# A change to a kernel

A Trainium2 kernel in raw Bass. Each change is traced through the code before it is run; then its result is given, and at the end why.

## The inputs

From the reference program:

~~~python
kernel_name = 'mk_gnn_resnorm_d4_gnn_r32_20a787'
~~~

The reference program's inputs, by name, type and shape:

~~~text
x: float32 [6250, 64]
src: int32 [100000]
dst: int32 [100000]
edge_attr_32: float32 [100000, 32]
edge_type_2: int32 [100000]
L0_gnn_relation_emb: float32 [2, 64]
L0_gnn_att_w: float32 [128, 1]
L0_gnn_att_b: float32 [1]
L0_gnn_W_w: float32 [64, 64]
L0_gnn_W_b: float32 [64]
L1_gnn_W_std: float32 [64, 64]
L1_gnn_a_src_std: float32 [64]
L1_gnn_a_dst_std: float32 [64]
L1_gnn_b_std: float32 [64]
L1_gnn_W_skip: float32 [128, 64]
L1_gnn_a_src_skip: float32 [64]
L1_gnn_a_dst_skip: float32 [64]
L1_gnn_b_skip: float32 [64]
L2_gnn_Wq: float32 [64, 64]
L2_gnn_bq: float32 [64]
L2_gnn_Wk: float32 [64, 64]
L2_gnn_bk: float32 [64]
L2_gnn_Wf: float32 [64, 64]
L2_gnn_bf: float32 [64]
L3_gnn_Wq: float32 [3, 64, 64]
L3_gnn_Wk: float32 [3, 64, 64]
L3_gnn_Wv: float32 [3, 64, 64]
L3_gnn_Wo: float32 [3, 64, 64]
L3_gnn_We: float32 [3, 32, 4]
L3_gnn_Wem: float32 [3, 160, 32]
L3_gnn_bem: float32 [3, 32]
L3_gnn_gn: float32 [3, 64]
L3_gnn_bn: float32 [3, 64]
L3_gnn_ge: float32 [3, 32]
L3_gnn_be: float32 [3, 32]
~~~

## The kernel

This version passes the check below. Parts that the changes do not touch are left out, as marked.

~~~python
from contextlib import ExitStack, contextmanager
import math
import numpy as np
import concourse.bass as bass
from concourse import mybir
# ... lines 6 to 11 stand in the diff
P = 128
N, E, D, DE, NH = 6250, 100000, 64, 32, 4
C = -(-N // P)
NP = P * C
K = 28
CHUNKS = 28
KT = K * CHUNKS
EP = P * KT
LOOPS = CHUNKS // 2
BIG = 1.0e30
REP = 4
# ... lines 23 to 26 left out
class Link:
    def __init__(self, eng, sem, base=0):
        self.eng, self.sem, self.base, self.n = eng, sem, base, 0
    def __call__(self, ins):
        self.n += 1
        ins.then_inc(self.sem, 1)
        self.eng.wait_ge(self.sem, self.base + self.n)
def scratch(nc, name, shape, dtype=F32):
    return nc.sbuf_tensor(f"{name}_{nc.next_id()}", shape, dtype)
# ... lines 36 to 74 left out
    def sbuf(self, name, shape, dtype=F32):
        return self.ctx.enter_context(scratch(self.nc, name, shape, dtype))
# ... lines 77 to 95 left out
def node_rows(dram):
    return dram.rearrange("(c p) w -> p c w", p=P)
def table_rows(dram):
    return dram.rearrange("(p c) w -> p c w", p=P)
def edge_rows(dram):
    return dram[0:EP, :].rearrange("(p k) w -> p k w", p=P)
# ... lines 102 to 105 left out
def bc(ap, n):
    return ap.unsqueeze(len(ap.shape)).to_broadcast([*ap.shape, n])
def mid(ap, n):
    return ap.unsqueeze(1).to_broadcast([ap.shape[0], n, ap.shape[1]])
def flat(ap):
    return ap.rearrange("p a b -> p (a b)")
MASK_ROWS = 16
# ... lines 113 to 118 left out
    return (work, later), (halves, dict(pairs=[P, 2, K, P]))
def start(nc, g, a):
    with phase(nc) as ph:
        tables, hots = start_tiles()
        work, later = ph.shared("work", *tables)
        halves, pairs = ph.shared("hots", *hots)
# ... lines 125 to 130 stand in the diff
def prepare(nc, g, a, ph, banks, tiles, halves, b_rows):
    s = ph.signals("dst_loaded loaded hist_done dve_link pool_link pe_done zeros_set zeroed b_zeroed acc_zeroed ready "
                   "first_rows firsts_ready keys_set keys_turned keys_stored", "onehot_ready onehot_used", prefix="start_")
# ... lines 134 to 146 left out
    zeros = ph.sbuf("zeros", [P, 1568])
# ... lines 148 to 150 left out
    sums = ph.sbuf("sums", [P, 4, C])
    bnd = ph.sbuf("bnd", [P, 8])
    set_i = ph.sbuf("set_i", [P, STEPS, PICKED], I32)
# ... lines 154 to 164 stand in the diff
    def _(sp):
# ... lines 166 to 181 stand in the diff
        act.dma_start(g.d_b64[0:EP, :].rearrange("(p k) w -> p (k w)", p=P).rearrange("p (r x) -> p r x", x=1568),
                      mid(zeros[:], KT * D // 1568)).then_inc(s["b_zeroed"], 16)
        for r in range(REP):
            act.dma_start(g.d_acc[r][0:2 * NP, :].rearrange("(p k) w -> p (k w)", p=P)
                          .rearrange("p (r x) -> p r x", x=1568),
                          mid(zeros[:], 2 * C * D // 1568)).then_inc(s["acc_zeroed"], 16)
            act.dma_start(g.d_acc[r][2 * NP:, :], zeros[:, 0:D]).then_inc(s["acc_zeroed"], 16)
        act.dma_start(g.d_b1[0:EP, :].rearrange("(p k) w -> p (k w)", p=P), zeros[:, 0:KT]).then_inc(s["zeroed"], 16)
        n = 1
        for d in (g.d_b1, g.d_b64, g.d_b96):
            act.dma_start(d[EP:EP + 2 * K, :], zeros[0:2 * K, 0:d.shape[1]]).then_inc(s["zeroed"], 16)
# ... lines 193 to 207 left out
        gp.iota(kpos, [[1, KT]], base=0, channel_multiplier=KT).then_inc(s["pool_link"], 1)
# ... lines 209 to 214 left out
    def _(v):
        link = Link(v, s["dve_link"])
# ... lines 217 to 249 left out
        nc.vector.tensor_copy(sums[:, 0], count[:]).then_inc(s["ready"], 1)
# ... lines 251 to 276 left out
        for part, ids in enumerate((hi_f, lo_f)):
# ... lines 278 to 282 left out
        link(nc.vector.tensor_scalar(set_i[:], set_i[:], 8, None, ALU.logical_shift_right))
        link(nc.vector.tensor_scalar(set_f[:], set_i[:], float(SET), None, ALU.mult))
        link(nc.vector.scalar_tensor_tensor(g.in_set[:], picked[:, 0], 1.0 / P, set_f[:], ALU.mult, ALU.subtract))
# ... lines 286 to 292 stand in the diff
        link(nc.vector.tensor_scalar(g.cut[:], g.same[:, 0:KT], -1.0, BIG, ALU.add, ALU.mult))
        link(nc.vector.tensor_tensor(work[:], dst_f[:, 2:KT + 2], dst_f[:, 1:KT + 1], ALU.is_equal))
# ... lines 295 to 304 left out
        nc.vector.tensor_scalar(bnd[:, 5:6], bnd[:, 4:5], -1.0, BIG, ALU.add, ALU.mult).then_inc(s["ready"], 1)
# ... lines 306 to 310 left out
    def _(pe):
# ... lines 312 to 315 left out
        with pe.Fori(0, LOOPS) as t:
            for b in range(2):
                pe.wait_ge(s["onehot_ready"][b], t + 1)
                for k in range(K):
                    mm = nc.tensor.matmul(ps_hist[:, 0:C], lo_hot[:, b, :, k], hi_hot[:, b, :, k],
                                          start=False, stop=False)
                mm.then_inc(s["onehot_used"][b], 1)
        nc.tensor.matmul(ps_hist[:, 0:C], zero_hot[:], zero_hot[:, 0:C],
                         start=False, stop=True).then_inc(s["hist_done"], 1)
        pe.wait_ge(s["ready"], 1)
# ... lines 326 to 332 stand in the diff
                         start=True, stop=True)
        nc.tensor.matmul(ps_w[:, 0:2], gat_wT[:, 0:2 * D], gat_a[:, 0:2], start=True, stop=True)
# ... lines 335 to 337 left out
def layer0_edges(nc, g, a, ph, banks, tiles, ready):
    BANK = 8
    SG = [(k, min(k + BANK, K)) for k in range(0, K, BANK)]
    KG = [(k, k + 4) for k in range(0, K, 4)]
# ... lines 342 to 346 left out
    b_rows, pairs, earlier, sums = (tiles[n] for n in "b_rows pairs earlier sums".split())
    b_f = ph.sbuf("b_f", [P, 2, D, K])
# ... lines 349 to 353 left out
    relw = ph.sbuf("relw", [P, 4, D])
    att_b = ph.sbuf("att_b", [P, 1])
    prod = ph.sbuf("prod", [P, C, D])
    rel_prod = ph.sbuf("rel_prod", [P, D])
    rel = ph.sbuf("rel", [P, 2])
    dot = ph.sbuf("dot", [P, C])
    prime = ph.sbuf("prime", [1, 2 * REP])
# ... lines 361 to 364 left out
    LINKS = 6
    @block.sync
    def _(sp):
# ... lines 368 to 370 left out
        with sp.Fori(0, LOOPS) as t:
            for b in range(2):
                cols = bass.ds((2 * t + b) * K, K)
                sp.wait_ge(s["b_turned"], 2 * t + b + 1)
                sp.dma_start(b_rows[:, 1 - b], edge_rows_after(g.d_b64, K)[:, cols, :]).then_inc(s["b_loaded"][1 - b], 16)
    @block.vector
    def _(v):
        nc.vector.memset(ps_same[0][:, 0:MASK_ROWS * K], 0.0)
        nc.vector.memset(mask_rows(ps_same[1])[:, :, 0:1], 0.0).then_inc(s["zeros_set"], 1)
        nc.vector.tensor_scalar(spare[:], g.pcol[:], float(2 * NP), None, ALU.add).then_inc(s["spread_link"], 1)
# ... lines 381 to 387 stand in the diff
            pre(nc.vector.tensor_reduce(rel[:, ty:ty + 1], rel_prod[:], AX.X, ALU.add))
            pre(nc.vector.tensor_tensor(rel[:, ty:ty + 1], rel[:, ty:ty + 1], att_b[:], ALU.add))
            nc.vector.tensor_scalar(g.attention[:, ty], dot[:], rel[:, ty:ty + 1], -1.0,
# ... lines 391 to 395 left out
        with v.Fori(0, LOOPS) as t:
            for b in range(2):
                chunk = 2 * t + b
                link = Link(v, s["dve_link"], chunk * LINKS)
                cols = bass.ds(chunk * K, K)
# ... lines 401 to 410 left out
                first = b_f[:, b, :, 0]
                link(nc.vector.scalar_tensor_tensor(first, g.seed[:, 0:D], g.same[:, bass.ds(chunk * K, 1)], first,
                                                    ALU.mult, ALU.add))
                for f0, f1 in SPREAD:
                    part = flat(b_f[:, b, f0:f1, :])
# ... lines 416 to 432 left out
                nc.vector.tensor_copy(idx[:, b], idx_f[:]).then_inc(s["idx_ready"][b], 1)
# ... lines 434 to 483 left out
    def _(gp):
# ... lines 485 to 508 left out
        for r in range(REP):
            for b in range(2):
                gp.wait_ge(added[b][r], 16 * (PER * LOOPS + 1))
        gp.wait_ge(s["x_spread"], 16 * C)
# ... lines 513 to 524 stand in the diff
    H = NH if kind == "multi" else 1
    R = D + 2 * H
# ... lines 527 to 540 stand in the diff
    return nc.vector.tensor_copy(out[:, width:width + heads], maxima)
def edges(nc, g, ph, banks, rows, tiles, ready, kind, a=None, update=False, clear=None):
    H = NH if kind == "multi" else 1
    FZ = D + H
    R = FZ + H
    table = {"gat": g.d_t66, "dot": g.d_t128, "multi": g.d_t160 if update else g.d_t128}[kind]
    TW = table.shape[1]
# ... lines 548 to 550 left out
    BW = spread.shape[1]
    seed0 = D + 1 if kind == "gat" else 0
    states = g.d_e72 if kind == "multi" else g.d_e66
    multi = kind == "multi"
# ... lines 555 to 558 left out
    PARTS = BW // MR
    PW = MR
    HF = D // H
    if multi:
        FR = HF // 2
        SCANS = [(h * HF + f, h * HF + f + FR, h * FR) for h in range(H) for f in range(0, HF, FR)]
    else:
        FR = FZ // 2 + 1
        SCANS = [(0, FR, 0), (FR, FZ, 0)]
    FA = SCANS[len(SCANS) // 2 - 1][1]
    LINES = [(k, k + K // 4) for k in range(0, K, K // 4)]
    X = COLS.get(kind, 0)
    KG = K - X
# ... lines 572 to 580 stand in the diff
    idx = ph.sbuf("idx", [P, 2, K], I32)
    given = ph.sbuf("given", [P, FZ])
    maxima = ph.sbuf("maxima", [P, H, K + 1])
    logits = ph.sbuf("logits", [P, H, K])
# ... lines 585 to 603 stand in the diff
    weights = ps_w[:, 0:H * K].rearrange("p (h k) -> p h k", k=K)
    keep_z = ps_w[:, H * K:2 * H * K].rearrange("p (h k) -> p h k", k=K)
    keep = flat(ps_keep)[:, 0:(H * FR if multi else FR) * K].rearrange("p (f k) -> p f k", k=K)
# ... lines 607 to 610 left out
    em_rows, em_out = (tiles[n] for n in ("em_rows", "em_out")) if multi else (None, None)
# ... lines 612 to 622 left out
    def step_keys(n):
        return g.d_key[bass.ds((n - 1) * X * P, X * P)].partition_broadcast(P)
    @block.sync
    def _(sp):
        if multi:
            sp.dma_start(w_cat[:], a["w_cat"]).then_inc(s["loaded"], 16)
            if not update:
                sp.dma_start(g.d_em[EP:EP + K, :], g.d_edge[0:K, :]).then_inc(s["em_stored"][1], 16)
            if update:
# ... lines 632 to 640 stand in the diff
        for c in range(2):
            if c:
                sp.wait_ge(s["b_turned"], c)
            sp.dma_start(b_rows[:], edge_rows(spread)[:, c * K:c * K + K, :]).then_inc(s["b_loaded"], 16)
        def one(t, b, more):
            chunk = 2 * t + b
            cols = bass.ds(chunk * K, K)
            if multi:
                if update:
                    sp.wait_ge(s["e_stored"][b], 16 * (t + 1))
                sp.sem_inc(s["sp_steps"], 1)
                sp.dma_start(e_rows[:, b], edge_rows(g.d_edge)[:, cols, :]).then_inc(s["e_loaded"][b], 16)
            sp.wait_ge(s["b_turned"], chunk + 2)
            sp.dma_start(b_rows[:], edge_rows_after(spread, 2 * K)[:, cols, :]).then_inc(s["b_loaded"], 16)
            if update:
                sp.sem_inc(s["sp_steps"], 1)
                sp.wait_ge(s["norm_filled"], chunk + 1)
# ... lines 658 to 667 stand in the diff
        pairs(sp, one)
        if multi and not update:
            sp.wait_ge(s["em_stored"][1], 16)
        if update:
            sp.wait_ge(s["em_loaded"][0], 16 * (CHUNKS + 1))
        if kind == "dot" or clear is not None:
            for b in range(2):
                sp.wait_ge(s["e_stored"][b], 16 * LOOPS)
# ... lines 676 to 695 left out
    def _(act):
# ... lines 697 to 702 left out
        def save_product(chunk, cols):
# ... lines 704 to 713 left out
            act.wait_ge(s["em_copied"], chunk + 2)
            act.dma_start(edge_rows(g.d_em)[:, cols, :], em_out[:]).then_inc(s["em_stored"][0], 16)
# ... lines 716 to 723 stand in the diff
            act.dma_start(prime[0:1, 4:5], g.d_x[0:1, 0:1]).then_inc(s["em_stored"][0], 16)
        act.wait_ge(s["state_init"], 1)
# ... lines 726 to 731 left out
        def one(t, b, more):
            chunk = 2 * t + b
            cols = bass.ds(chunk * K, K)
# ... lines 735 to 739 left out
            if update:
# ... lines 741 to 747 left out
                act.wait_ge(s["e_ready"][b], t + 1)
                act.dma_start(edge_rows(g.d_edge)[:, cols, :], e_rows[:, b]).then_inc(s["e_stored"][b], 16)
            if update:
                act.wait_ge(s["spread_done"], (PARTS + 1) * (chunk + 2))
# ... lines 752 to 757 stand in the diff
                nc.scalar.activation(keep_z[:, :, 1:], factors[:, 0, :, 1:], ACT.Exp)
            nc.scalar.activation(first_f[:], factors[:, 0, :, 0], ACT.Exp).then_inc(s["exps_done"], 1)
# ... lines 760 to 779 stand in the diff
            act.wait_ge(s["em_stored"][0], 16 * (CHUNKS + 1))
# ... lines 781 to 797 stand in the diff
            with pe.Fori(0, LOOPS - 1) as t:
                for b in range(2):
                    columns(2 * t + b + AHEAD + 3, 1 - b)
        def join_tails():
            pe.wait_ge(s["tails_wide"], 1)
            nc.tensor.transpose(ps_t[0:FZ, 0:P], g.tail[:, 0:FZ], g.ident[:])
            nc.tensor.transpose(ps_t[0:FZ, P:2 * P], wide[:], g.ident[:]).then_inc(s["tails_turned"], 1)
            pe.wait_ge(s["tails_joined"], 1)
            nc.tensor.transpose(ps_b[:, 0:FZ], sm[:, 0:P], g.ident[0:FZ, 0:FZ])
            nc.tensor.transpose(ps_b[:, FZ:2 * FZ], mx[:, 0:P], g.ident[0:FZ, 0:FZ]).then_inc(s["tails_given"], 1)
# ... lines 808 to 811 left out
        def turn(n, b):
            for half, (q0, q1) in enumerate(HALVES):
                if half:
                    pe.wait_ge(s["e_copied"], 2 * n + 1)
                for q in range(q0, q1):
                    mm = nc.tensor.transpose(ps_eT[:, (q - q0) * P:(q - q0 + 1) * P],
                                             e_columns(b, q), g.ident[:])
                mm.then_inc(s["e_turned"], 1)
        def sums(chunk, b, round_):
# ... lines 821 to 826 left out
            for i, (q0, q1) in enumerate(HALVES):
                mm = nc.tensor.matmul(ps_em[:, i, 0:(q1 - q0) * P], g.ident[:], em_rows[:, 0, 4 * q0:4 * q1, :],
# ... lines 829 to 831 left out
            for i, (q0, q1) in enumerate(HALVES):
                mm = nc.tensor.matmul(ps_em[:, i, 0:(q1 - q0) * P], g.ident[:], rows[:, b, 4 * q0:4 * q1, 0:DE],
                                      start=False, stop=True)
            mm.then_inc(s["pre_ready"], 1)
        with pe.Fori(0, LOOPS) as t:
            for b in range(2):
                chunk = 2 * t + b
                if update:
                    sums(chunk, b, t)
                    pe.wait_ge(s["e_ready"][b], t + 1)
                else:
                    pe.wait_ge(s["e_loaded"][b], 16 * (t + 1))
                turn(chunk, b)
                pe.wait_ge(s["em_copied"], chunk + 1)
                for i, q0, q1 in THIRDS:
                    for q in range(q0, q1):
                        if q % 4 == 0:
                            pe.wait_ge(s["e_copied"], 2 * chunk + q // 4 + 1)
                        mm = nc.tensor.matmul(ps_both[:, i, (q - q0) * (16 + P):(q - q0 + 1) * (16 + P)], e_T[:, q, :], w_cat[:],
# ... lines 851 to 886 stand in the diff
            nc.vector.memset(zeros[:], 0.0).then_inc(s["zeros_set"], 1)
        nc.vector.memset(maxima[:], -BIG)
        nc.vector.memset(values[:, 1], 0.0)
# ... lines 890 to 893 left out
        for b in range(2):
            v.sem_inc(s["states_turned"], 1)
# ... lines 896 to 900 left out
        def spread_part(chunk, b, start, i, before):
            if i == 0:
                v.wait_ge(s["b_turned"], chunk + 1)
                first = b_f[:, b, :, 0]
# ... lines 905 to 908 left out
            part = flat(b_f[:, b, i * PW:(i + 1) * PW, :])
            mask = ps_same[:, 0:PW * K]
            nc.vector.tensor_tensor_scan(part, mask, part, 0.0, ALU.mult, ALU.add).then_inc(s["spread_done"], 1)
# ... lines 912 to 919 stand in the diff
            G, B, V = rows[:, b], b_f[:, b].rearrange("p f k -> p k f"), values[:, b]
            cut_c = g.cut[:, bass.ds(chunk * K, K)]
# ... lines 922 to 924 left out
            v.wait_ge(s["gathered"][b], 16 * (KG * (t + 1) - (X * AHEAD if b == 0 else 0)))
            nc.vector.tensor_copy(idx[:, b], g.src[:, bass.ds((chunk + 2) * K, K)]).then_inc(s["idx_ready"][b], 1)
# ... lines 927 to 945 left out
                nc.vector.tensor_tensor(e, norm, mid(gs[:, 1], K), ALU.add).then_inc(s["e_ready"][b], 1)
# ... lines 947 to 966 left out
            for h in range(H):
                last = nc.vector.tensor_tensor_scan(maxima[:, h, 1:], cut_c, logits[:, h], maxima[:, h, 0:1],
# ... lines 969 to 972 left out
            nc.vector.tensor_tensor(factors[:, 0], factors[:, 0], maxima[:, :, 1:], ALU.subtract).then_inc(s["logits_done"], 1)
# ... lines 974 to 977 left out
            v.wait_ge(s["states_turned"], chunk + 1)
# ... lines 979 to 981 left out
            nc.vector.tensor_copy(V[:, D:FZ, :], weights)
            nc.vector.tensor_tensor(V[:, 0:D, :].rearrange("p (h d) k -> p h d k", h=H),
# ... lines 984 to 989 stand in the diff
                                    bc(first_f[:], HF), ALU.mult)
            link(nc.vector.tensor_tensor(given[:, D:FZ], before[:, D:FZ], first_f[:], ALU.mult))
            v.wait_ge(s["rows_used"][b], t + 2)
# ... lines 993 to 997 left out
            for f0, f1, m in SCANS:
                last = nc.vector.tensor_tensor_scan(flat(V[:, f0:f1, :]), flat(keep[:, m:m + f1 - f0, :]),
                                                    flat(V[:, f0:f1, :]), 0.0, ALU.mult, ALU.add)
                if f1 == FA:
                    last.then_inc(s["states_half"], 1)
# ... lines 1003 to 1011 stand in the diff
        nc.vector.memset(sm[:, 0:1], 0.0)
        nc.vector.tensor_copy(g.tail[:, 0:R], values[:, 1, :, K - 1])
        widen_maxima(nc, wide, values[:, 1, FZ:R, K - 1], D, H).then_inc(s["tails_wide"], 1)
        link = Link(v, s["join_link"])
        v.wait_ge(s["tails_wide"], 1)
        v.wait_ge(s["tails_turned"], 1)
# ... lines 1018 to 1021 left out
        nc.vector.tensor_tensor(fac[:, 0], fac[:, 0], mx[:, 1:], ALU.subtract).then_inc(s["tails_shifted"], 1)
        v.wait_ge(s["tails_exp"], 1)
        link(nc.vector.tensor_tensor(fac[:, 1], fac[:, 1], ps_t[0:FZ, 0:P], ALU.mult))
# ... lines 1025 to 1038 stand in the diff
                  rows_T=[width + (1 if extra else 0), 2, GC, P])
    return turned, tiles
def nodes(nc, g, ph, banks, turned, tiles, kind, rows=None, bias=None, gelu=False, renew=False, w_o=None, h_norm=None, copy=None,
          store=None,
          width=D, weights=None, from_sbuf=False, extra=False, out_w=0, out=None, tables=(),
          spread=None, seed=None):
    H = NH if kind == "multi" else 1
    FZ = D + H
    R = FZ + H
    states = g.d_e72 if kind == "multi" else g.d_e66
    gat, multi, summing = kind == "gat", kind == "multi", kind == "sum"
# ... lines 1050 to 1053 left out
    PARTS, BUFS = 2 * REP, PART_BUFS
    if mix:
        order = [("mix", 0)]
# ... lines 1057 to 1059 left out
        order = [("project", j) for j in range(NG)]
    if not out_w:
        order = [o for o in order if o[0] == "mix"]
    place = {o: i for i, o in enumerate(order)}
    per = 512 // out_w if out_w else GC
    pieces = [(k, min(k + per, GC)) for k in range(0, GC, per)]
    NB = len(pieces)
    kin = width + (1 if extra else 0)
    groups = GROUPS
    loads = [x for x in (w_o, h_norm, bias, None if from_sbuf else weights) if x is not None]
# ... lines 1070 to 1074 left out
    agg, part, st, own, tmp = (tiles[n] for n in "agg part st own tmp".split())
# ... lines 1076 to 1081 left out
    gs = ph.sbuf("gs", [P, 2, D])
# ... lines 1083 to 1090 left out
    ps_turn, ps_mix, ps_out = (banks[:, 1], banks[:, 2]), banks[:, 3], banks[:, 4:4 + NB]
# ... lines 1092 to 1094 left out
    def _(sp):
# ... lines 1096 to 1101 left out
        def load_sums(j):
            for ty in range(2):
                for r in range(REP):
                    sums = table_rows(g.d_acc[r][ty * NP:(ty + 1) * NP, :])[:, slice(*groups[j]), :]
                    sp.dma_start(part[:, j % BUFS, ty, r, :].rearrange("p (c f) -> p c f", f=D),
                                 sums).then_inc(s[f"collected{j}"], 16)
# ... lines 1108 to 1110 left out
        for j, (c0, c1) in enumerate(groups if store is not None else ()):
            sp.wait_ge(s["normed"], 2 * j + 2)
            sp.dma_start(node_rows(store)[:, c0:c1, :], g.x[:, c0:c1, :]).then_inc(s["stored"], 16)
# ... lines 1114 to 1122 stand in the diff
            sp.wait_ge(s["tabled"], 16 * len(tables) * NG)
        if loads:
            sp.wait_ge(s["loaded"], 16 * len(loads))
    @block.vector
    def _(v):
        link = Link(v, s["dve_link"])
        def join():
# ... lines 1130 to 1134 left out
            nc.vector.tensor_tensor(fac2[:, 1], given[:, 1], both[:], ALU.subtract).then_inc(s["scanned"], 1)
            v.wait_ge(s["tails_exp"], 1)
            nc.vector.tensor_tensor(fac2[:, 0], fac2[:, 0], edge_state[:, 0:FZ], ALU.mult)
            link(nc.vector.tensor_tensor(fac2[:, 1], fac2[:, 1], given[:, 0], ALU.mult))
            nc.vector.tensor_tensor(merged[:, 0:FZ], fac2[:, 0], fac2[:, 1], ALU.add)
            nc.vector.tensor_copy(merged[:, FZ:R], both[:, D:FZ]).then_inc(s["scanned"], 1)
        if not summing:
# ... lines 1142 to 1149 stand in the diff
            cols = slice(*groups[j])
            v.wait_ge(s[f"collected{j}"], 16 * (PARTS if summing else GC))
            if summing:
# ... lines 1153 to 1155 left out
                for ty in range(2):
                    by_node = sums[:, ty, 0].rearrange("p (c f) -> p c f", f=D)
                    last = nc.vector.tensor_tensor(by_node, by_node, bc(g.attention[:, ty, cols], D), ALU.mult)
# ... lines 1159 to 1162 left out
            if not gat:
# ... lines 1164 to 1167 left out
                for h in range(H):
                    w = D // H
                    last = nc.vector.tensor_tensor(agg[:, cols, h * w:(h + 1) * w],
# ... lines 1171 to 1187 left out
            nc.vector.tensor_tensor(fresh[:, cols, :], own[:], mid(bias_sb[:], GC), ALU.add).then_inc(s["summed"], 1)
# ... lines 1189 to 1336 left out
    return dict(s, copied=NB * NG)
def layer(nc, g, node, edge=None):
    with phase(nc) as ph:
        turned, rows = ph.shared("turned", *[f for f, _ in (node_tiles(**node), edge_tiles(**edge) if edge else ({}, {}))])
        wide, chunk = ph.shared("wide", *[f for _, f in (node_tiles(**node), edge_tiles(**edge) if edge else ({}, {}))])
        banks = ph.psum("banks", [P, 8, 512])[:]
        ph.now = ph.block()
        ready = nodes(nc, g, ph, banks, turned, wide, **node)
        if edge:
            edges(nc, g, ph, banks, rows, chunk, ready, **edge)
class Graph:
    pass
def build(nc, a, out):
    g = Graph()
    with ExitStack() as ctx:
        def sb(name, shape, dt=F32):
# ... lines 1353 to 1366 stand in the diff
        g.dst0, g.idx_join = sb("dst0", [P, 1], I32), sb("idx_join", [P, 1], I32)
        g.idx_first, g.idx_last = sb("idx_first", [P, C], I32), sb("idx_last", [P, C], I32)
        g.seed, g.tail = sb("seed", [P, 96]), sb("tail", [P, 72])
        g.given = sb("given", [P, 2 * 68])
        g.gat_w = sb("gat_w", [P, 2, D + 2])
        g.d_x = a["x_pad"]
        g.d_acc = [dram(f"d_acc{r}", [ACC_ROWS, D]) for r in range(REP)]
        g.d_b1, g.d_b64, g.d_b96 = (dram(f"d_b{w}", [B_ROWS, w]) for w in (1, 64, 96))
# ... lines 1375 to 1378 left out
        g.d_em = dram("d_em", [EP + K, DE])
        g.d_key = dram("d_key", [(STEPS + 1) * PICKED * P])
# ... lines 1381 to 1397 stand in the diff
        layer(nc, g, dict(kind="dot", rows=g.x, copy=g.h, weights=a["l3_w0"], extra=True, out_w=192,
                          tables=[(g.d_t128, 0, 128), (g.d_q64, 128, 192)], spread=(g.d_b64, 128, 192),
# ... lines 1400 to 1405 left out
        layer(nc, g, dict(kind="multi", w_o=a["w_o"][2], h_norm=a["h_norm"][2], store=out))
# ... lines 1407 to 1468 left out
~~~

## The check

Each version is built for the chip and then run in the instruction-level simulator with its race detector on. The run must end, and the outputs must be finite and agree with the reference within bounds. A version can fail by a data race, a semaphore race, a deadlock, NaN or inf, wrong values, a read of memory that it has not written, or a refusal by the build. The simulator fills memory that was never written with NaN and refuses most reads of bytes that still belong to an earlier tile.

## Change 1, to the kernel above

~~~diff
--- before.py
+++ after.py
@@ -6,6 +6,7 @@
 F32 = mybir.dt.float32
 I32 = mybir.dt.int32
 BF16 = mybir.dt.bfloat16
+F32R = mybir.dt.float32r
 ALU = mybir.AluOpType
 ACT = mybir.ActivationFunctionType
 AX = mybir.AxisListType
@@ -125,6 +126,7 @@
         later.update(pairs)
         later["b_rows"] = ph.sbuf("b_rows", [P, 2, K, D])[:]
         banks = ph.psum("banks", [P, 8, 512])[:]
+        g.key = ph.sbuf("key", [P, KT])
         ph.now = ph.block(drained=False)
         ready = prepare(nc, g, a, ph, banks, work, halves, later["b_rows"])
         layer0_edges(nc, g, a, ph, banks, later, ready)
@@ -154,11 +156,11 @@
     set_f = ph.sbuf("set_f", [P, STEPS, PICKED])
     picked = ph.sbuf("picked", [P, 2, STEPS, PICKED])
     set_row = ph.sbuf("set_row", [P, STEPS + 1, PICKED])
-    turned_keys = ph.sbuf("turned_keys", [(STEPS + 1) * PICKED, P])
+    turned_keys = ph.sbuf("turned_keys", [P, len(KEY_TURNS), P])
     gat_wT = ph.sbuf("gat_wT", [D, D + 2 * D])
     gat_a = ph.sbuf("gat_a", [D, 4])
     ps_hist, ps_cum, ps_tot, ps_w = (banks[:, i] for i in range(2, 6))
-    ps_turn = ps_cum[0:(STEPS + 1) * PICKED, 128:256]
+    ps_turn = [ps_cum[0:r1 - r0, P * (i + 1):P * (i + 2)] for i, (r0, r1) in enumerate(KEY_TURNS)]
     block = ph.now
     LOADS = 7
     @block.sync
@@ -166,16 +168,18 @@
         sp.dma_start(dst_i, a["dst_ext"]).then_inc(s["dst_loaded"], 16)
         sp.dma_start(src_i, a["src_pad"]).then_inc(s["loaded"], 16)
         sp.dma_start(typ_i, a["type_pad"]).then_inc(s["loaded"], 16)
-        sp.dma_start(g.x[:], node_rows(a["x_pad"])).then_inc(s["loaded"], 16)
+        sp.dma_start(g.x, node_rows(a["x_pad"])).then_inc(s["loaded"], 16)
         sp.dma_start(gat_wT[:], a["gat_wT"]).then_inc(s["loaded"], 16)
         sp.dma_start(gat_a[:], a["gat_a"]).then_inc(s["loaded"], 16)
         sp.dma_start(g.gat_w[:, 0, 0:D], a["gat_w_skip"]).then_inc(s["loaded"], 16)
         sp.dma_start(g.gat_w[0:D, 1, 0:D], a["gat_w_std"]).then_inc(s["loaded"], 16)
         sp.wait_ge(s["dst_loaded"], 16)
         sp.wait_ge(s["loaded"], 16 * LOADS)
-        sp.wait_ge(s["keys_set"], 2)
-        sp.dma_start(g.d_key.rearrange("(r p) -> r p", p=P), turned_keys[:]).then_inc(s["keys_stored"], 16)
-        sp.wait_ge(s["keys_stored"], 16)
+        sp.wait_ge(s["keys_set"], 1 + len(KEY_TURNS))
+        for i, (r0, r1) in enumerate(KEY_TURNS):
+            sp.dma_start(g.d_key.rearrange("(r p) -> r p", p=P)[r0:r1, :],
+                         turned_keys[0:r1 - r0, i]).then_inc(s["keys_stored"], 16)
+        sp.wait_ge(s["keys_stored"], 16 * len(KEY_TURNS))
     @block.scalar
     def _(act):
         act.wait_ge(s["zeros_set"], 1)
@@ -286,7 +290,8 @@
         nc.vector.tensor_tensor(set_row[:, 0:STEPS, :], set_f[:], picked[:, 1], ALU.add).then_inc(s["keys_set"], 1)
         v.wait_ge(s["keys_set"], 1)
         v.wait_ge(s["keys_turned"], 1)
-        nc.vector.tensor_copy(turned_keys[:], ps_turn).then_inc(s["keys_set"], 1)
+        for i, (r0, r1) in enumerate(KEY_TURNS):
+            nc.vector.tensor_copy(turned_keys[0:r1 - r0, i], ps_turn[i]).then_inc(s["keys_set"], 1)
         table_row(g.dst0[:], dst_i[:, 1:2], lo_i[:, 0:1], lo_f[:, 0:1], hi_f[:, 0:1])
         link(nc.vector.scalar_tensor_tensor(g.key[:], typ_i[:], float(NP), g.src[:, 0:KT], ALU.mult, ALU.add))
         link(nc.vector.tensor_copy(g.row[:], row_i[:]))
@@ -326,7 +331,9 @@
         nc.tensor.matmul(ps_cum[:, 0:C], g.before[:], sums[:, 0], start=True, stop=True)
         nc.tensor.matmul(ps_tot[:, 0:C], g.ones[:], sums[:, 0], start=True, stop=True).then_inc(s["pe_done"], 1)
         pe.wait_ge(s["keys_set"], 1)
-        nc.tensor.transpose(ps_turn, flat(set_row[:]), g.ident[:]).then_inc(s["keys_turned"], 1)
+        for i, (r0, r1) in enumerate(KEY_TURNS):
+            mm = nc.tensor.transpose(ps_turn[i], flat(set_row[:])[:, r0:r1], g.ident[:])
+        mm.then_inc(s["keys_turned"], 1)
         pe.wait_ge(s["loaded"], 16 * LOADS)
         pe.wait_ge(s["ready"], 2)
         nc.tensor.matmul(ps_tot[0:68, 128:256], bnd[:, 5:6].to_broadcast([P, 68]), g.ident[:],
@@ -381,7 +388,7 @@
         v.wait_ge(s["spread_link"], 1)
         pre = Link(v, s["spread_link"], 1)
         v.wait_ge(s["loaded"], 32)
-        pre(nc.vector.tensor_tensor(prod[:], g.x[:], mid(relw[:, 0], C), ALU.mult))
+        pre(nc.vector.tensor_tensor(prod[:], g.x, mid(relw[:, 0], C), ALU.mult))
         pre(nc.vector.tensor_reduce(dot[:], prod[:], AX.X, ALU.add))
         for ty in range(2):
             pre(nc.vector.tensor_tensor(rel_prod[:], relw[:, 2 + ty], relw[:, 1], ALU.mult))
@@ -513,12 +520,17 @@
 NG = 7
 GC = C // NG
 GROUPS = [(j * GC, (j + 1) * GC) for j in range(NG)]
-COLS = {"gat": 4}
+COLS = {"gat": 7}
 PICKED = max(COLS.values())
 AHEAD = 0
 STEPS = AHEAD + CHUNKS
 SETS = 7
 SET = C // SETS
+RING = 5
+EARLY = 3
+HIGH = -4096
+KEYS = (STEPS + 1) * PICKED
+KEY_TURNS = [(r, min(r + P, KEYS)) for r in range(0, KEYS, P)]
 assert SETS * SET == C
 def edge_tiles(kind, update=False, clear=None, **_):
     X = COLS.get(kind, 0)
@@ -527,14 +539,15 @@
     TW = {"gat": D + 2, "dot": 2 * D, "multi": 2 * D + DE if update else 2 * D}[kind]
     BW = {"gat": 1, "dot": D, "multi": D + DE if update else D}[kind]
     EW = DE if kind == "multi" else 1
-    tiles = dict(b_rows=[P, K, BW], b_f=[P, 2, BW, K], values=[P, 2, R, K], state=[P, 2, K, R],
+    tiles = dict(b_rows=[P, K, BW], b_f=[P, 2, BW, K], values=[P, 2, R, K], state=[P, K, R],
                  prod=[P, K, D if kind != "gat" else 1], e_rows=[P, 2, K, EW],
                  e_T=[P, K // 4 if kind == "multi" else 1, P], sq=[P, K, EW],
-                 zeros=[P, K if clear is not None else 1, 96])
+                 zeros=[P, 96])
+    tiles.update(mx=[D + H, P + 1], sm=[D + H, P + 1], fac=[D + H, 2, P])
     if kind == "multi":
         tiles.update(em_rows=[P, 1, K, EW], em_out=[P, K, EW])
     if X:
-        tiles.update(hot=[P, 2, X, SETS, P], keys=[P, 2, X, P], found=[P, X, SET, TW])
+        tiles.update(keys=[P, X, P], found=[P, max(EARLY, X - EARLY), TW, SET])
     return dict(rows=[P, 2, K, TW]), tiles
 def widen_maxima(nc, out, maxima, width, heads):
     nc.vector.tensor_copy(out[:, 0:width].rearrange("p (h d) -> p h d", h=heads), bc(maxima, width // heads))
@@ -572,9 +585,9 @@
     s = ph.signals("pool_steps sp_steps we_read state_init dve_link logits_done exps_done loaded e_turned e_copied "
                    "we_product we_ready em_copied norm_filled pre_ready gelu_done centred squared var_ready rooted tail_saved "
                    "b_loaded b_turned spread_done mask_ready factors_wide states_done states_turned zeros_set "
-                   "states_half tails_wide tails_turned join_link tails_shifted tails_exp tails_joined tails_given "
-                   "hot_made cols_done cols_taken first_copied first_link",
-                   "idx_ready e_loaded gathered rows_used stored e_ready e_stored keys_loaded em_loaded em_stored", "edge_")
+                   "states_half tails_wide tails_turned join_link tails_shifted tails_exp tails_joined tails_given stored "
+                   "hot_link hot_made keys_loaded cols_done cols_taken pair_link first_link pairs_made",
+                   "idx_ready e_loaded gathered rows_used e_ready e_stored em_loaded em_stored", "edge_")
     rows = rows["rows"]
     b_rows, b_f, values, state, prod, e_rows, e_T, sq, zeros = (
         tiles[n] for n in "b_rows b_f values state prod e_rows e_T sq zeros".split())
@@ -585,19 +598,19 @@
     factors = ph.sbuf("factors", [P, 2, H, K])
     first_f = ph.sbuf("first_f", [P, H])
     stat = ph.sbuf("stat", [P, 2, K])
-    w_cat = ph.sbuf("w_cat", [P, 16 + P])
-    we_rows = ph.sbuf("we_rows", [P, K, NH])
-    gs = ph.sbuf("gs", [P, 2, DE])
+    if multi:
+        w_cat = ph.sbuf("w_cat", [P, 16 + P])
+        we_rows = ph.sbuf("we_rows", [P, K, NH])
+        gs = ph.sbuf("gs", [P, 2, DE])
     prime = ph.sbuf("prime", [1, 5])
     wide = ph.sbuf("tail_maxima", [P, FZ])
-    mx, sm = ph.sbuf("mx", [FZ, P + 1]), ph.sbuf("sm", [FZ, P + 1])
-    fac = ph.sbuf("fac", [FZ, 2, P])
+    mx, sm, fac = (tiles[n] for n in "mx sm fac".split())
     if X:
         member = ph.sbuf("member", [P, X, SET])
-        hot, keys, found = tiles["hot"], tiles["keys"], tiles["found"]
-        first_rows = g.row.rearrange("p (s c) -> p s c", c=SET)[:, :, 0]
-        ps_first = banks[:, 0, 0:SETS]
-        ps_cols = [banks[:, 1 + i, 0:SET * TW] for i in range(X)]
+        hot = ph.sbuf("hot", [P, 2, X, SETS, P], F32R)
+        keys, found = tiles["keys"], tiles["found"]
+        heads = found[:, 0].rearrange("p w c -> p (w c)").rearrange("p (c w) -> p c w", w=TW)
+        ps_cols = [banks[:, i % RING, 0:SET * TW] for i in range(X)]
     ps_eT, ps_em, ps_both, ps_same, ps_w, ps_keep = (
         banks[:, 0], banks[:, 1:3], banks[:, 1:4], banks[:, 5, 256:] if X else banks[:, 4], banks[:, 5], banks[:, 6:8])
     same_w = ps_same[:, 0:MR * K].rearrange("p (f k) -> p f k", k=K)
@@ -632,9 +645,9 @@
                 sp.dma_start(em_rows[:, 0], edge_rows(g.d_em)[:, 0:K, :]).then_inc(s["em_loaded"][0], 16)
                 sp.dma_start(gs[:], a["e_norm"].partition_broadcast(P)).then_inc(s["loaded"], 16)
         for n in range(1, AHEAD + 4 if X else 1):
-            if n > 2:
-                sp.wait_ge(s["hot_made"], X * (n - 2))
-            sp.dma_start(keys[:, n % 2], step_keys(n)).then_inc(s["keys_loaded"][n % 2], 16)
+            if n > 1:
+                sp.wait_ge(s["hot_made"], n - 1)
+            sp.dma_start(keys, step_keys(n)).then_inc(s["keys_loaded"], 16)
         if clear is not None:
             sp.wait_ge(s["zeros_set"], 1)
         sp.wait_ge(ready["spread_done"], 16 * C)
@@ -658,10 +671,10 @@
                 sp.dma_start(em_rows[:, 0], edge_rows_after(g.d_em, K)[:, cols, :]).then_inc(s["em_loaded"][0], 16)
             if X and more:
                 sp.sem_inc(s["sp_steps"], 1)
-                sp.wait_ge(s["hot_made"], X * (chunk + AHEAD + 2))
-                sp.dma_start(keys[:, b], step_keys(chunk + AHEAD + 4)).then_inc(s["keys_loaded"][b], 16)
+                sp.wait_ge(s["hot_made"], chunk + 3)
+                sp.dma_start(keys, step_keys(chunk + 4)).then_inc(s["keys_loaded"], 16)
             if clear is not None:
-                sp.dma_start(edge_rows(clear)[:, cols, :], zeros[:]).then_inc(s["e_stored"][b], 16)
+                sp.dma_start(edge_rows(clear)[:, cols, :], mid(zeros[:], K)).then_inc(s["e_stored"][b], 16)
             if kind == "dot":
                 sp.dma_start(edge_rows(g.d_edge)[:, cols, :],
                              edge_rows(a["edge_pad"])[:, cols, :]).then_inc(s["e_stored"][b], 16)
@@ -716,8 +729,26 @@
         def turn_b(chunk, b):
             act.wait_ge(s["b_loaded"], 16 * (chunk + 1))
             nc.scalar.copy(b_f[:, b], b_rows[:].rearrange("p k f -> p f k")).then_inc(s["b_turned"], 1)
+        def one_hots(n, place, first=False):
+            if not first:
+                act.wait_ge(s["cols_done"], X * (n - 2))
+            act.wait_ge(s["keys_loaded"], 16 * n)
+            for j in range(SETS):
+                last = nc.scalar.activation(hot[:, place, :, j, :], keys, ACT.Abs,
+                                            bias=g.row[:, j * SET:j * SET + 1], scale=-1.0)
+            last.then_inc(s["hot_link"], 1)
+        def one_hots_end(n, place):
+            act.wait_ge(s["hot_link"], n)
+            for i0, i1 in ((0, X // 2), (X // 2, X)):
+                part = hot[:, place, i0:i1].rearrange("p x s e -> p (x s e)")
+                last = nc.scalar.activation(part, part, ACT.Relu, bias=1.0, scale=-1.0)
+            last.then_inc(s["hot_made"], 1)
+        act.dma_start(prime[0:1, 0:1], g.d_x[0:1, 0:1]).then_inc(s["stored"], 16)
+        if X:
+            for n in range(1, 3):
+                one_hots(n, n % 2, True)
+                one_hots_end(n, n % 2)
         for b in range(2):
-            act.dma_start(prime[0:1, b:b + 1], g.d_x[0:1, 0:1]).then_inc(s["stored"][b], 16)
             if update:
                 act.dma_start(prime[0:1, 2 + b:3 + b], g.d_x[0:1, 0:1]).then_inc(s["e_stored"][b], 16)
         if multi:
@@ -752,6 +783,8 @@
                 widen_mask((chunk + 2) * K)
             if multi:
                 save_product(chunk, cols)
+            if X and more:
+                one_hots(chunk + 3, 1 - b)
             act.wait_ge(s["logits_done"], chunk + 1)
             nc.scalar.activation(weights, factors[:, 1], ACT.Exp)
             if multi:
@@ -760,20 +793,22 @@
             for h in range(H):
                 wide = nc.scalar.activation(keep[:, h * FR:(h + 1) * FR, 1:], mid(factors[:, 0, h, 1:], FR), ACT.Exp)
             wide.then_inc(s["factors_wide"], 1)
+            if X and more:
+                one_hots_end(chunk + 3, 1 - b)
             act.wait_ge(s["spread_done"], (PARTS + 1) * (chunk + 1) + 1)
             turn_b(chunk + 2, b)
-            act.wait_ge(s["stored"][b], 16 * (t + 1))
+            act.wait_ge(s["stored"], 16 * (chunk + 1))
             act.wait_ge(s["states_half"], chunk + 1)
-            nc.scalar.copy(state[:, b, :, 0:FA], values[:, b, 0:FA, :].rearrange("p f k -> p k f"))
+            nc.scalar.copy(state[:, :, 0:FA], values[:, b, 0:FA, :].rearrange("p f k -> p k f"))
             act.wait_ge(s["states_done"], chunk + 1)
-            nc.scalar.copy(state[:, b, :, FA:], values[:, b, FA:, :].rearrange("p f k -> p k f")).then_inc(s["states_turned"], 1)
+            nc.scalar.copy(state[:, :, FA:], values[:, b, FA:, :].rearrange("p f k -> p k f")).then_inc(s["states_turned"], 1)
             act.wait_ge(s["states_turned"], chunk + 3)
-            act.dma_start(edge_rows(states)[:, cols, :], state[:, b]).then_inc(s["stored"][b], 16)
+            act.dma_start(edge_rows(states)[:, cols, :], state[:]).then_inc(s["stored"], 16)
         pairs(act, one)
         act.wait_ge(s["tails_shifted"], 1)
         nc.scalar.activation(flat(fac[:]), flat(fac[:]), ACT.Exp).then_inc(s["tails_exp"], 1)
+        act.wait_ge(s["stored"], 16 * (CHUNKS + 1))
         for b in range(2):
-            act.wait_ge(s["stored"][b], 16 * (LOOPS + 1))
             if update:
                 act.wait_ge(s["e_stored"][b], 16 * (LOOPS + 1))
         if multi:
@@ -781,17 +816,20 @@
     @block.tensor
     def _(pe):
         def columns(n, place, first=False):
+            pe.wait_ge(s["hot_made"], n)
             for i in range(X):
-                if not first:
-                    pe.wait_ge(s["cols_taken"], X * (n - 2) + i + 1)
-                pe.wait_ge(s["hot_made"], X * (n - 1) + i + 1)
+                if i >= RING:
+                    pe.wait_ge(s["cols_taken"], X * (n - 1) + i - RING + 1)
+                elif not first:
+                    last_user = max(x for x in range(X) if x % RING == i)
+                    pe.wait_ge(s["cols_taken"], X * (n - 2) + last_user + 1)
                 for j in range(SETS):
-                    mm = nc.tensor.matmul(ps_cols[i], hot[:, place, i, j, :],
-                                          flat(g.proj[:, j * SET:(j + 1) * SET, :]),
-                                          start=j == 0, stop=j == SETS - 1)
+                    for part in range(2):
+                        mm = nc.tensor.matmul(ps_cols[i], hot[:, place, i, j, :], flat(g.pair[:, part, j]),
+                                              start=(j, part) == (0, 0), stop=(j, part) == (SETS - 1, 1))
                 mm.then_inc(s["cols_done"], 1)
         if X:
-            pe.wait_ge(ready["result_copied"], ready["copied"])
+            pe.wait_ge(s["pairs_made"], SETS)
             columns(1, 1, True)
             for n in range(2, AHEAD + 3):
                 columns(n, n % 2)
@@ -851,36 +889,35 @@
                                               start=True, stop=True)
                 mm.then_inc(s["we_product"], 1)
         join_tails()
-    LINKS = {"gat": 6, "dot": 7, "multi": 12 if update else 6}[kind] + (2 if X else 0)
+    LINKS = {"gat": 6, "dot": 7, "multi": 12 if update else 6}[kind] + (3 if X else 0)
     @block.vector
     def _(v):
-        def one_hots(place, loads):
-            v.wait_ge(s["keys_loaded"][place], 16 * loads)
-            for i in range(X):
-                nc.vector.tensor_tensor(hot[:, place, i], mid(keys[:, place, i, :], SETS), bc(ps_first, P),
-                                        ALU.is_equal).then_inc(s["hot_made"], 1)
-        def pick(n, out, link):
-            link(nc.vector.tensor_tensor(member[:], mid(g.iota[:, 0:SET], X), bc(g.in_set[:, n - 1, :], SET), ALU.is_equal))
-            for i in range(X):
+        def split_table():
+            link = Link(v, s["pair_link"])
+            for j in range(SETS):
+                part = g.proj[:, j * SET:(j + 1) * SET, :]
+                link(nc.vector.tensor_scalar(heads.bitcast(I32), part.bitcast(I32), HIGH, None, ALU.bitwise_and))
+                nc.vector.tensor_copy(g.pair[:, 0, j].rearrange("p w c -> p c w"), heads)
+                nc.vector.tensor_tensor(g.pair[:, 1, j].rearrange("p w c -> p c w"), part, heads,
+                                        ALU.subtract).then_inc(s["pairs_made"], 1)
+                v.wait_ge(s["pairs_made"], j + 1)
+        def take(n, buf, i0, i1, link):
+            if i0 == 0:
+                link(nc.vector.tensor_tensor(member[:], mid(g.iota[:, 0:SET], X), bc(g.in_set[:, n - 1, :], SET),
+                                             ALU.is_equal))
+            for i in range(i0, i1):
                 v.wait_ge(s["cols_done"], X * (n - 1) + i + 1)
-                nc.vector.tensor_tensor(found[:, i], ps_cols[i].rearrange("p (c w) -> p c w", w=TW),
-                                        bc(member[:, i], TW), ALU.mult).then_inc(s["cols_taken"], 1)
-            v.wait_ge(s["cols_taken"], X * n)
-            link(nc.vector.tensor_reduce(out, found.rearrange("p x c w -> p x w c"), AX.X, ALU.add))
+                nc.vector.tensor_tensor(found[:, i - i0], ps_cols[i].rearrange("p (w c) -> p w c", c=SET),
+                                        mid(member[:, i], TW), ALU.mult).then_inc(s["cols_taken"], 1)
+            v.wait_ge(s["cols_taken"], X * (n - 1) + i1)
+            link(nc.vector.tensor_reduce(rows[:, buf, KG + i0:KG + i1, :], found[:, 0:i1 - i0], AX.X, ALU.add))
         for b in range(2):
             nc.vector.tensor_copy(idx[:, b], g.src[:, b * K:b * K + K]).then_inc(s["idx_ready"][b], 1)
         for b in range(2):
             v.sem_inc(s["rows_used"][b], 1)
         if X:
-            nc.vector.tensor_copy(ps_first, first_rows).then_inc(s["first_copied"], 1)
-            v.wait_ge(s["first_copied"], 1)
             v.wait_ge(ready["result_copied"], ready["copied"])
-            one_hots(1, 1)
-            one_hots(0, 1)
-            link = Link(v, s["first_link"])
-            for n in range(AHEAD):
-                pick(n + 1, rows[:, 0, KG - X * (AHEAD - n):K - X * (AHEAD - n), :], link)
-                one_hots((n + 3) % 2, (n + 4) // 2)
+            split_table()
         v.wait_ge(ready["spread_done"], 16 * C)
         v.wait_ge(ready["seeded"], 16)
         if clear is not None:
@@ -912,8 +949,9 @@
         for i in range(PARTS):
             spread_part(0, 0, 0, i, g.seed[:, seed0:seed0 + BW])
         if X:
-            pick(AHEAD + 1, rows[:, 0, KG:K, :], link)
-            one_hots((AHEAD + 3) % 2, (AHEAD + 4) // 2)
+            link = Link(v, s["first_link"])
+            take(1, 0, 0, EARLY, link)
+            take(1, 0, EARLY, X, link)
         def one(t, b, more):
             chunk = 2 * t + b
             link = Link(v, s["dve_link"], chunk * LINKS)
@@ -984,6 +1022,8 @@
                                     G[:, :, v0:v0 + D].rearrange("p k (h d) -> p h d k", h=H),
                                     weights.unsqueeze(2).to_broadcast([P, H, HF, K]),
                                     ALU.mult).then_inc(s["rows_used"][b], 1)
+            if X and (more or b == 0):
+                take(chunk + 2, 1 - b, 0, EARLY, link)
             before = values[:, 1 - b, 0:FZ, K - 1]
             nc.vector.tensor_tensor(given[:, 0:D].rearrange("p (h d) -> p h d", h=H),
                                     before[:, 0:D].rearrange("p (h d) -> p h d", h=H),
@@ -1003,9 +1043,7 @@
             last.then_inc(s["states_done"], 1)
             v.wait_ge(s["states_done"], chunk + 1)
             if X and (more or b == 0):
-                pick(chunk + AHEAD + 2, rows[:, 1 - b, KG:K, :], link)
-            if X and more:
-                one_hots(b, t + 2 + AHEAD // 2 + b)
+                take(chunk + 2, 1 - b, EARLY, X, link)
             assert link.n == LINKS or not more, (kind, update, link.n)
         pairs(v, one)
         nc.vector.memset(mx[:, 0:1], -BIG)
@@ -1025,14 +1063,14 @@
         nc.vector.tensor_tensor_scan(sm[:, 1:], fac[:, 0], fac[:, 1], sm[:, 0:1], ALU.mult, ALU.add).then_inc(s["tails_joined"], 1)
         v.wait_ge(s["tails_given"], 1)
         link(nc.vector.tensor_copy(g.given[:, 0:2 * FZ], ps_b))
-PART_BUFS = 4
+PART_BUFS = 2
 TURNS = ((0, 4), (4, GC))
 assert C == NG * GC and GC <= 8
 def node_tiles(kind, width=D, extra=False, w_o=None, out_w=0, out=None, **_):
     R = D + 2 * (NH if kind == "multi" else 1)
     summing = kind == "sum"
     tiles = dict(agg=[P, C, D], part=[P, PART_BUFS if summing else 1, 2, REP, GC * D if summing else 1],
-                 st=[P, C, 1 if summing else R], own=[P, GC, D], tmp=[P, GC, D])
+                 st=[P, C, 1 if summing else R], own=[P, 1 if summing else GC, D], tmp=[P, GC, D])
     if out is None and out_w:
         tiles["out"] = [P, C, out_w]
     turned = dict(agg_T=[D + 1 if summing else D, 2 if w_o is not None else 1, GC, P],
@@ -1114,9 +1152,10 @@
         if store is not None:
             sp.wait_ge(s["stored"], 16 * NG)
         for j, (c0, c1) in enumerate(groups if out_w else ()):
+            if summing and j + BUFS < NG:
+                sp.wait_ge(s["summed"], j + 1)
+                load_sums(j + BUFS)
             sp.wait_ge(s["result_copied"], NB * (j + 1))
-            if summing and j + BUFS < NG:
-                load_sums(j + BUFS)
             for d, f0, f1 in tables:
                 sp.dma_start(table_rows(d)[:, c0:c1, :], out[:, c0:c1, f0:f1]).then_inc(s["tabled"], 16)
         if out_w:
@@ -1142,8 +1181,6 @@
             join()
         if extra:
             nc.vector.memset(rows_T[width:width + 1], 1.0).then_inc(s["ones_set"], 1)
-        if width > D:
-            link(nc.vector.tensor_copy(rows[:, :, 0:D], g.x[:]))
         if loads:
             v.wait_ge(s["loaded"], 16 * len(loads))
         def finish(j):
@@ -1353,14 +1390,14 @@
             return ctx.enter_context(nc.sbuf_tensor(name, shape, dt))
         def dram(name, shape, dt=F32):
             return nc.dram_tensor(name, shape, dt, kind="Internal").ap()
-        g.x, g.h = sb("x", [P, C, D]), sb("h", [P, C, D])
+        g.xh = sb("xh", [P, C, 2 * D])
+        g.x, g.h = g.xh[:, :, 0:D], g.xh[:, :, D:2 * D]
         g.ident, g.ones, g.iota = sb("ident", [P, P]), sb("ones", [P, P]), sb("iota", [P, P])
         g.before, g.after = sb("before", [P, P]), sb("after", [P, P])
         g.pcol = sb("pcol", [P, 1])
         g.row = sb("row", [P, C])
         g.same, g.cut = sb("same", [P, KT + 2 * K]), sb("cut", [P, KT])
         g.src = sb("src", [P, KT + 2 * K], I32)
-        g.key = sb("key", [P, KT])
         g.in_set = sb("in_set", [P, STEPS, PICKED])
         g.attention = sb("attention", [P, 2, C])
         g.pass_cut = sb("pass_cut", [68, P])
@@ -1381,17 +1418,16 @@
         start(nc, g, a)
         def w_edges(i):
             return {k: a[k][i] for k in ("w_cat", "e_norm")}
-        with scratch(nc, "proj", [P, C, D + 2]) as proj:
-            g.proj = proj
+        with scratch(nc, "proj", [P, C, D + 2]) as proj, scratch(nc, "pair", [P, 2, SETS, D + 2, SET], F32R) as pair:
+            g.proj, g.pair = proj, pair
             gat = dict(out=proj, out_w=D + 2, from_sbuf=True, tables=[(g.d_t66, 0, D + 2)],
                        spread=(g.d_b1, D + 1, D + 2), seed=(g.d_t66, D + 2))
             std = dict(gat, weights=g.gat_w[0:D, 1, :])
             layer(nc, g, dict(kind="sum", rows=g.x, w_o=a["l0_w"], **std), dict(kind="gat"))
             with nc.Fori(0, 3):
                 layer(nc, g, dict(kind="gat", rows=g.h, bias=a["b_std"], gelu=True, **std), dict(kind="gat"))
-            with scratch(nc, "stacked", [P, C, 2 * D]) as stacked:
-                layer(nc, g, dict(kind="gat", rows=stacked, bias=a["b_std"], gelu=True, width=2 * D,
-                                  **dict(gat, weights=g.gat_w[:, 0, :])), dict(kind="gat", clear=g.d_b96))
+            layer(nc, g, dict(kind="gat", rows=g.xh, bias=a["b_std"], gelu=True, width=2 * D,
+                              **dict(gat, weights=g.gat_w[:, 0, :])), dict(kind="gat", clear=g.d_b96))
             layer(nc, g, dict(kind="gat", rows=g.x, bias=a["b_skip"], renew=True, weights=a["l2_w"], extra=True,
                               out_w=3 * D, tables=[(g.d_t128, 0, 2 * D), (g.d_q64, 2 * D, 3 * D)],
                               spread=(g.d_b64, 2 * D, 3 * D), seed=(g.d_q64, D)), dict(kind="dot", a=a))
~~~

### Trace

1. Hunks in order.
- `F32R` is added, and `g.key` moves into the start phase.
- `turned_keys`/`ps_turn` split by `KEY_TURNS`; the sync, Vector and PE sides of `keys_set`, `keys_turned` and `keys_stored` follow.
- `g.x` becomes a view.
- `COLS` goes 4→7, with `RING=5`, `EARLY=3`, `HIGH=-4096`.
- Edge tiles: `state` single, `zeros` [P,96], `mx/sm/fac` shared, `keys` single, `found` [P,4,TW,SET].
- `hot` becomes a phase tensor in F32R; `ps_cols` uses banks 0–4; `stored` and `keys_loaded` become single semaphores.
- One-hots move from Vector to ScalarE (`hot_link`, `hot_made`).
- PE `columns` uses `g.pair` in two parts; Vector gets `split_table` and `take`; `LINKS` +3.
- Nodes: `PART_BUFS` 4→2, `own` shrinks, `load_sums` moves, the copy of `g.x` is dropped.
- Build: `g.xh`, `pair`; `stacked` goes.

2. Key turning. KEYS = 29*7 = 203, so KEY_TURNS = (0,128),(128,203). `ps_turn` is columns 128:256 on 128 partitions and 256:384 on 75 partitions of `ps_cum`'s bank. Could the second transpose harm the first? The Trainium skill's PSUM page says `first_mm` clears bits, not data, and nothing accumulates here. `mm.then_inc(s["keys_turned"], 1)` sits on the last transpose, and matmuls complete in program order. `keys_set` reaches 1+2 = 3, which sync awaits; `keys_stored` reaches 32. Each chunk's 75- or 128-row DMA matches its source rows. Closed.

3. One-hot arithmetic. `ACT.Abs` with `bias=g.row[...]`, `scale=-1.0` gives |row−key|, and Relu of 1−that is 1 at equality and 0 at any integer distance. Input `keys` [P,7,128] matches `hot[:, place, :, j, :]` [P,7,128]. The Relu reads what Abs wrote on the same engine: `act.wait_ge(s["hot_link"], n)` stands between, with one increment per step on the last of seven Abs. The Relu halves are slots 0:3 and 3:7. Legal on ScalarE, with bias a [P,1] pointer or a constant.

4. `keys` is now one buffer. Prelude: load 1; wait `hot_made` 1; load 2; wait 2; load 3. Chunk c waits c+3 and loads c+4. `hot_made` n follows the Relus, after all Abs reads. Only one load is in flight ahead of its consumer, so 16*n is exact. Last trip with `more`: chunk 25 waits 28 and loads 29, within 29 rows; the earlier code also issued load 29. Its final completion wait is not printed in the new version, and nothing there reads it.

5. `hot` places. Step n uses n%2; `one_hots(chunk + 3, 1 - b)` at chunk 0 is step 3, place 1. It waits `cols_done` 7*(n−2) = 7, so step 1's matmuls are done. At chunk 25, step 28 waits 182 = step 26. PE waits `hot_made` n. Closed.

6. PSUM ring. `SET*TW` = 462 ≤ 512 fp32. Step n: i=5 waits `cols_taken` 7(n−1)+1, i=6 waits 7(n−1)+2: bank users 0 and 1 read. For i=0, `last_user` is 5, so 7(n−2)+6; i=1 waits 7(n−2)+7; i=2 waits 7(n−2)+3. Every bank's previous reader is awaited. Banks 5–7 hold weights, masks and keep, untouched by the ring. `join_tails` waits `tails_wide`, after all takes. Node banks: PE waits `pairs_made` 7, which Vector raises after `result_copied`.

7. Does it deadlock? ScalarE chunk c waits for all columns of step c+1, needing `cols_taken` 7c+2, produced by the early take in Vector chunk c−1 (prelude for c=0). It also waits key load c+3, issued by sync chunk c−1 after `hot_made` c+2, raised in ScalarE chunk c−1. ScalarE's steps 1 and 2 precede `turn_b` but need only sync and keys. No cycle.

8. `take`. Chunks 0..26 take steps 2..28; PE's Fori ends at 2*12+1+3 = 28. `found[:, i - i0]` needs 3 then 4 slots; max(3,4) = 4. The reduce is linked before the second group overwrites. Shapes: PSUM (w c)→[P,66,7], `mid(member[:, i], TW)` [P,66,7], reduce to [P,n,66] into columns 21:24 and 24:28. Could the earlier take overwrite `rows[:, 1 - b]` still being read? Its readers were Vector's in chunk−1, where `rows_used` was awaited. Links: member plus two reduces = 3, matching `LINKS`.

9. `split_table`. Mask −4096 keeps the upper 20 bits; the remainder has at most 12 significant bits, so two parts carry the fp32 value if F32R keeps 12, a width the Trainium skill does not state. `heads` is overwritten only after `pairs_made` j+1. The pair layout [w,c] flattens to 462, as the PSUM view expects. `start` on (0,0), `stop` on (6,1): one group over 14 matmuls. Both operands are F32R, written as F32R by their producers.

10. Single `state`: prime gives 16; chunk c waits 16(c+1), so DMA c−1 has landed before both copies; the end waits 16*29. `zeros` broadcast [P,28,96] matches. `mx/sm/fac` are written only at the edge tail and are private by then.

11. Nodes. `part` slot j%2 is reloaded by group j+2. Was the removed wait on `result_copied` needed? The new `summed` j+1 stands before the load; whether a summing group raises it exactly once after its last `part` read is in left-out lines. As `agg` must be announced to PE, nothing printed contradicts it. The load now precedes the `result_copied` wait, so a pipelined group j+2 is not starved. `collected{j}` is per group.

12. `g.xh`: the skip layer's first half is `g.x`, where it was copied before; the second half is `g.h`, the buffer earlier layers update. Values match if new rows land in the upper half, as with `stacked`.

13. Space for the sum layer, from printed shapes: globals about 41 KiB, proj 12936, pair 25872, rows 14784, wide 43460, hot 50176 bytes: about 185 KiB plus small tensors, under the skill's 208. Left-out tensors could break it. `keys` overlaps node `own`/`tmp`, but sync issues it only after the last `result_copied`.

14. Forecast: every printed count closes. The riskiest access is PE rewriting bank 0 or 1 within a step, closed by `pe.wait_ge(s["cols_taken"], X * (n - 1) + i - RING + 1)`. Remaining doubt lies in `summed`, space and F32R rules. A pass is expected.

Verdict before the run: it passes the check (chance of passing: 73 in 100).

### Result

The version failed with a data race.

~~~text
RaceCondition: Single-core race (core 0)
WRITE(wide_11575) without proper synchronization with prior op READ(wide_11575) that updates node_spread_done to 784, but this WRITE only waited on node_spread_done >= 0 since its last clear or decrement (3936 increments before that are not counted). Both are SDMA packets (numbered per (queue, engine) ring, over the whole run, in the order their producers registered them): prior is packets on SWDGE queue 0 (qPoolDynamic) engines 0,1,2,3,4,5,6,7,8,9,10,11,12,13,14,15 (#6132 on engine 0); current is packets on HWDGE queue of SP (qSPDynamicHW) engines 0,1,2,3,4,5,6,7,8,9,10,11,12,13,14,15 (#626 o [cut]
Prior Instruction I-12595 :  PL DMACopy out=[dt.float32@d_b96_set:[[96, 106624], [1, 96]]] in=[dt.float32@wide_11575_set+20016:[[21890, 128], [1, 96]], dt.int32@idx_first_set+48:[[49, 128], [1, 1]], R[Pool_last_index_12593]] queue=qPoolDynamic mode=Copy oob_is_err=True cce_op=AluOpType.bypass single_packet=False ant_dge_precooked=False  update:S[node_spread_done]+=16
Current Instruction I-12621 :  SP DMACopy out=[dt.float32@wide_11575_set+20098:[[21890, 128], [1, 896]]] in=[dt.float32@d_em_set:[[25088, 128], [1, 896]]] queue=qSPDynamicHW mode=Copy oob_is_err=True cce_op=AluOpType.bypass single_packet=False ant_dge_precooked=True  update:S[edge_em_loaded0]+=16
~~~

## Trying a fix

The prior op is Pool's spread into `d_b96`, reading the node tile `out` at words 20016 to 20111 of the shared `wide_11575`. The current op is sync's first load of `em_rows`, writing 20098 to 20993; it waited `node_spread_done >= 0`, not 784 = 16*49. The message's packet text is cut. The load stands before `sp.wait_ge(ready["spread_done"], 16 * C)`. With tiles laid in order, halving `state` (`state=[P, K, R]`) removes 2016 words and `mx`, `sm`, `fac` add 514, so `em_rows` starts at 20098 instead of 21600, below `out`'s end at 20112. The load must follow the last spread's completion. Moving it behind the existing wait keeps the smaller tiles and does not depend on offsets. Other printed early loads go to private tensors or `keys`, clear of `out` in Pool's spreads.

~~~diff
--- before.py
+++ after.py
@@ -643,5 +643,4 @@
                 sp.dma_start(g.d_em[EP:EP + K, :], g.d_edge[0:K, :]).then_inc(s["em_stored"][1], 16)
             if update:
-                sp.dma_start(em_rows[:, 0], edge_rows(g.d_em)[:, 0:K, :]).then_inc(s["em_loaded"][0], 16)
                 sp.dma_start(gs[:], a["e_norm"].partition_broadcast(P)).then_inc(s["loaded"], 16)
         for n in range(1, AHEAD + 4 if X else 1):
@@ -652,4 +651,6 @@
             sp.wait_ge(s["zeros_set"], 1)
         sp.wait_ge(ready["spread_done"], 16 * C)
+        if update:
+            sp.dma_start(em_rows[:, 0], edge_rows(g.d_em)[:, 0:K, :]).then_inc(s["em_loaded"][0], 16)
         for c in range(2):
             if c:
~~~

The load now follows a wait for all 784 increments, and sync has already waited for the table stores that also read `out`. It remains the first `em_loaded[0]` increment, so its counts stay at 16 per chunk plus one. No printed spread depends on this load, so no wait cycle appears, and no space is added. The remaining risk is a second fault later in the run, or wrong values, that the race stopped short of showing. Chance of passing: 83 in 100.

The patched version passed the check.

The run confirms that the check passes with the load behind the wait; the patched version was not run on a chip. The patch cures the fault and gives up only the overlap of this load with the remaining spreads. The end of `out` at 20112 rests partly on a left-out layer call, though the read in the message ends there. Listing `em_out` before `em_rows` in `edge_tiles` might also mend it; this was not run, it would again rest on placement alone, and the first write to `em_out` is in left-out lines.

## Why change 1 failed

Placement alone protected the early load in the passing kernel. The Trainium skill's DMA page gives the basis: nothing orders DMAs across the 16 engines, and the ordering a kernel author has is the completion semaphore, so a load into bytes that a DMA on another queue may still read has to be ordered behind that DMA's completion, here by a wait for its full count. Here the spread runs on Pool's queue and the load on sync's. Only within one ring, that is one queue of one DMA engine, does a later packet's write come after an earlier packet's read. On a chip the load could replace the last 14 floats of the final column's rows before they are copied out (not run).

The trace in hindsight. Step 10 went wrong by omission. Its sentence "`mx/sm/fac` are written only at the edge tail and are private by then" holds for those tiles, and its counts for the single `state` hold too. It did not ask where the later tiles of the overlay go: halving `state` moves them down by 2016 words, and inserting `mx`, `sm` and `fac` takes back only 514. It assumed that untouched tiles keep safe neighbours.

Step 13 did ask the overlay question, but only for `keys` in the sum layer, and never visited the update layer. Its answer there also names the wrong tiles: by the printed sizes `keys` starts at float 6478, which in the sum layer lies inside `part` (3136 to 10304); it meets `own` and `tmp` in the layers whose nodes and edges are both of kind `gat`.

For `multi` with `update`, the node tiles before `out` add to 7568, and the printed 160-wide table and 96-wide spread suggest 256 for `out`, so the comparison with the `edge_tiles` sizes could be made before the run. In that layer Vector's first printed writes to the overlaid tiles stand below its own wait on `spread_done`; the sync load did not.

The doubts listed in step 14 (`summed`, space, F32R) were not what failed, and the patched version leaves those lines as they are.

To carry over. When a change resizes or inserts tiles in a buffer that two stages overlay, recompute the offsets of the later tiles for every layer kind, and test each write, by a DMA or by an engine, that no wait orders behind the earlier stage against the reads and writes of that stage that may still be in flight.
